# A change to a kernel

A Trainium2 kernel in raw Bass for eight cores. Each change is traced through the code before it is run; then its result is given, and at the end why.

## The inputs

The reference program's inputs, by name, type and shape, before any split over the cores:

~~~text
x: float32 [8, 256, 128]
ctx_512: float32 [8, 1601, 64]
L0_xattn_Wq: float32 [128, 128]
L0_xattn_bq: float32 [128]
L0_xattn_Wk: float32 [64, 128]
L0_xattn_bk: float32 [128]
L0_xattn_Wv: float32 [64, 128]
L0_xattn_bv: float32 [128]
L0_xattn_Wo: float32 [128, 128]
L0_xattn_bo: float32 [128]
L0_ffn_gamma1: float32 [128]
L0_ffn_Wq: float32 [128, 128]
L0_ffn_bq: float32 [128]
L0_ffn_Wdown: float32 [128, 64]
L0_ffn_bdown: float32 [64]
L0_ffn_Wup: float32 [64, 256]
L0_ffn_bup: float32 [256]
L0_ffn_Wo: float32 [128, 128]
L0_ffn_bo: float32 [128]
L0_ffn_gamma2: float32 [128]
L0_ffn_Wg: float32 [128, 8]
L0_ffn_bg: float32 [8]
L0_ffn_We: float32 [8, 128, 128]
L1_xattn_Wq: float32 [128, 1024]
L1_xattn_Wk: float32 [64, 1024]
L1_xattn_Wv: float32 [64, 1024]
L1_xattn_Wo: float32 [1024, 128]
L1_xattn_bo: float32 [128]
L1_ffn_w1: float32 [512, 128]
L1_ffn_conv_w: float32 [512, 1, 3]
L1_ffn_conv_b: float32 [512]
L1_ffn_w2: float32 [128, 512]
L2_xattn_Wq: float32 [128, 128]
L2_xattn_bq: float32 [128]
L2_xattn_Wk: float32 [64, 128]
L2_xattn_bk: float32 [128]
L2_xattn_Wv: float32 [64, 128]
L2_xattn_bv: float32 [128]
L2_ffn_macro_w: float32 [128, 4]
L2_ffn_micro_w: float32 [4, 128, 2]
L2_ffn_gate_w: float32 [8, 128, 256]
L2_ffn_up_w: float32 [8, 128, 256]
L2_ffn_down_w: float32 [8, 256, 128]
L3_xattn_Wq: float32 [128, 128]
L3_xattn_Wkv: float32 [256, 64]
L3_xattn_Wo: float32 [128, 128]
L3_ffn_gate_w: float32 [32, 128]
L3_ffn_gate_bias: float32 [32]
L3_ffn_w_gate: float32 [32, 64, 128]
L3_ffn_w_up: float32 [32, 64, 128]
L3_ffn_w_down: float32 [32, 128, 64]
L3_ffn_sh_gate: float32 [128, 128]
L3_ffn_sh_up: float32 [128, 128]
L3_ffn_sh_down: float32 [128, 128]
~~~

## The kernel

This version passes the check below. Parts that the changes do not touch are left out, as marked.

~~~python
import math
from contextlib import ExitStack
import concourse.bass as bass
from concourse import mybir
F32 = mybir.dt.float32
F16 = mybir.dt.float16
BF16 = mybir.dt.bfloat16
ALU = mybir.AluOpType
ACT = mybir.ActivationFunctionType
AX = mybir.AxisListType
P = 128
CORES = 8
B, S, D, DC, LK = 1, 256, 128, 64, 1601
NT = B * S // P
QT = S // P
# ... lines 16 to 39 left out
        first = last = None
        for k, handle in enumerate(sorted(taken, key=lambda h: h.num)):
            first = handle.num if k == 0 or handle.num != last + 1 else first
            last = handle.num
            runs[first] = last
        for first, last in runs.items():
            nc.gpsimd.sem_clear(range(first, last + 1))
        nc.all_engine_barrier()
    def sem(n):
        handle = stack.enter_context(nc.semaphore(f"{name}_{n}"))
        taken.append(handle)
        return handle
    runs = {}
    stack.callback(clear)
    return sem
class Weights:
    def __init__(self, nc, stack, name, sources, views, room):
        self.tile, self.loads, self.each, start = {}, [], {}, 0
        self.nc, self.stack, self.name, self.sources = nc, stack, name, sources
        self.arrived = stack.enter_context(nc.semaphore(f"{name}_weights"))
        for n, src in sources.items():
            shape, parts = views.get(n, (src.shape, [tuple(slice(None) for _ in src.shape)]))
            words = math.prod(shape[1:])
            tile = room[0:shape[0], start:start + words]
            self.tile[n] = tile if len(shape) == 2 else tile.rearrange("p (a b) -> p a b", a=shape[1])
            self.loads += [(self.tile[n][part], src) for part in parts]
            start += words
        self.all = 16 * len(self.loads)
    def tiles(self, *names):
        return [self.tile[n] for n in names]
    def load_each(self, sp, *names):
        for n in names:
            self.each[n] = self.stack.enter_context(self.nc.semaphore(f"{self.name}_{n}_here"))
            sp.dma_start(self.tile[n], self.sources[n]).then_inc(self.each[n], 16)
    def load_part(self, sp, n, key, part):
        self.each[key] = self.stack.enter_context(self.nc.semaphore(f"{self.name}_{key}_here"))
        sp.dma_start(self.tile[n][:, part, :], self.sources[n][:, part, :]).then_inc(self.each[key], 16)
    def load(self, sp):
        for dst, src in self.loads:
# ... lines 79 to 87 stand in the diff
        self.nc, self.g, self.stats, self.xn = nc, g, sb("stats", [P, NT, 6]), sb("xn", [P, NT, D])
        self.stats_done, self.moments_done, self.std_done = sem("stats_done"), sem("moments_done"), sem("std_done")
        self.rstd_done, self.xn_done, self.turned, self.xnT_done = sem("rstd_done"), sem("xn_done"), sem("xn_turned"), sem("xnT_done")
    def by_vector(self, dve):
        nc, g, stats = self.nc, self.g, self.stats
        for t in range(NT):
            nc.vector.bn_stats(stats[:, t, :], g.x[:, t, :]).then_inc(self.stats_done, 1)
        for t in range(NT):
            dve.wait_ge(self.stats_done, t + 1)
            nc.vector.bn_aggr(g.mv[:, t, :], stats[:, t, :]).then_inc(self.moments_done, 1)
        dve.wait_ge(self.std_done, 1)
        nc.vector.reciprocal(g.rstd[:, :], g.std[:, :]).then_inc(self.rstd_done, 1)
        dve.wait_ge(self.rstd_done, 1)
        for t in range(NT):
            nc.vector.tensor_scalar(self.xn[:, t, :], g.x[:, t, :], g.mv[:, t, 0:1], g.rstd[:, t:t + 1], ALU.subtract, ALU.mult).then_inc(self.xn_done, 1)
    def root(self, act):
        nc, g = self.nc, self.g
        act.wait_ge(self.moments_done, NT)
        nc.scalar.activation(g.std[:, :], g.mv[:, :, 1], ACT.Sqrt, bias=g.cols[:, 0:1]).then_inc(self.std_done, 1)
    def turn(self, pe, bank):
        for t in range(NT):
            pe.wait_ge(self.xn_done, t + 1)
            self.nc.tensor.transpose(bank[:, t * P:(t + 1) * P], self.xn[:, t, :], self.g.ident[:, :]).then_inc(self.turned, 1)
    def turned_out(self, act, bank):
        act.wait_ge(self.turned, NT)
        self.nc.scalar.activation(self.g.xnT[:, 0, :], bank[:, 0:S], ACT.Copy).then_inc(self.xnT_done, 1)
class ExpertSplit:
    PARTS, RAW, MOST = 4, 3, 5
    def __init__(self, nc, g, stack, sem, name, w):
        self.nc = nc
        self.raw = [stack.enter_context(nc.sbuf_tensor(f"{name}_raw_w{k}", [P, self.MOST, P], F32)) for k in range(self.RAW)]
        self.jobs = []
        for parts, n in zip([*g.experts["w16"], [g.experts["sel"]]], ("wg", "wu", "wd", "sel")):
            rows_, chunks = w[n].shape[0], w[n].shape[1]
            for k in range(self.PARTS):
                self.jobs.append((w[n], rows_, slice(k * chunks // self.PARTS, (k + 1) * chunks // self.PARTS), parts))
# ... lines 124 to 149 left out
        before = [k for k in range(job) if len(self.jobs[k][3]) == 2]
# ... lines 151 to 158 left out
def small_attention(nc, g, name, w, ahead, scale, experts, first=None):
    H, DH, HG, W = 16, 8, 4, 32
    G, HV, MROW = H // HG, DH + 1, 0
    N = HG * P
    SB, MB, PB = 2, 3, 4
# ... lines 164 to 167 left out
    WIDTHS = [(0, 512), (512, 512), (1024, 512), (1536, LK - 1536)]
    TAIL = len(WIDTHS) - 1
    with ExitStack() as c:
        sem = semaphores(nc, c, name)
        sb = lambda n, s, d=F32: c.enter_context(nc.sbuf_tensor(f"{name}_{n}", s, d))
        pb = lambda n, s: c.enter_context(nc.psum_tensor(f"{name}_{n}", s, F32))
# ... lines 174 to 187 left out
        warm = sb("warm", [P, 1])
        split = ExpertSplit(nc, g, c, sem, name, experts)
        stage = sb("stage", [DC, LK]) if first else None
        ps_s, ps_m = [pb(f"ps_s{i}", [P, 2 * N]) for i in range(SB)], [pb(f"ps_m{i}", [P, 512]) for i in range(MB)]
        ps_o = pb("ps_o", [P, P])
# ... lines 193 to 213 left out
        timed += [(head - 3, dict(kind="Q1", g=0)), (head - 2.9, dict(kind="QD", g=0))]
# ... lines 215 to 225 left out
        for u in range(G * QT):
# ... lines 227 to 229 left out
            q2 = dict(kind="Q2", **f)
# ... lines 231 to 233 left out
            for i, (j, k) in enumerate(pieces):
                timed.append((window + i * KT / len(pieces), dict(kind="M", j=j, piece=k, first=i == 0, **f)))
# ... lines 236 to 246 left out
        incs = {"S": dict(qk=1, ex=1), "PV": dict(pv=1), "M": dict(mm=1, mr=1), "MF": dict(nm=1), "K": {}, "K0": {}, "KD": {}, "KW": {}, "WS": {}, "V": {}, "QA": {},
                "Q1": dict(mj=1, mf=1), "QD": {}, "Q2": dict(mj=1, mf=1),
                "A": dict(ac=1), "TA": {}, "T": dict(mj=1, mf=1, rc=1), "W": dict(mj=1, mf=1), "O": dict(mj=1, mf=1), "B": {}, "E": {}}
        plan = Plan(timed, incs, dict(qk=0, ex=0, pv=PB, mm=0, mr=0, nm=0, mj=0, mf=1, ac=0, rc=0))
        sides = {(op["kind"], op["u"]): op for op in plan.steps if op["kind"] == "Q2"}
        turns = [op for op in plan.steps if op["kind"] in ("S", "K", "V", "QA")]
        for i, op in enumerate(turns):
            op["slot"], op["prior"] = ps_s[i % SB], turns[i - SB] if i >= SB else None
# ... lines 255 to 266 left out
        lent = [op for op in plan.steps if op["kind"] in ("M", "Q1", "Q2", "T", "W", "O")]
        for i, op in enumerate(lent):
            op["bank"], op["before"] = ps_m[i % MB], lent[i - MB] if i >= MB else None
        turn_bank = ps_m[MB - 1]
        def bank_free(engine, op):
            before = op["before"]
            if before and before["kind"] == "M":
# ... lines 274 to 298 left out
        def _(pe):
# ... lines 300 to 317 left out
            def keep_busy(times, bank=ps_m[1]):
                for k in range(times):
                    nc.tensor.matmul(bank[:, 0:P], g.ones[:, :], g.ones[:, :], start=True, stop=True)
# ... lines 321 to 326 left out
            def turn_back(op, bank, groups):
                taken = g.ident[:, :].rearrange("p (h r) -> p h r", r=W)[:, :, 0:HV]
                for gg in groups:
                    r = nc.tensor.matmul(bank[:, gg * HG * HV:(gg + 1) * HG * HV].rearrange("p (h d) -> p h d", d=HV),
                                         acc[:, gg, op["q"] * P:(op["q"] + 1) * P], taken, start=True, stop=True)
                return r
            def emit(op):
# ... lines 334 to 344 left out
                elif k == "PV":
# ... lines 346 to 353 left out
                    for i, t in enumerate(CHUNKS[op["chunk"]]):
                        n = rows(t)
                        for j in range(HG):
                            h0 = (op["g"] * HG + j) * HV
                            r = nc.tensor.matmul(ps_o[W * j:W * j + HV, 0:P], v[0:n, t, h0:h0 + HV],
                                                 prob[0:n, m % PB, i * N + j * P:i * N + (j + 1) * P], start=t == 0, stop=t == KT - 1)
                    r.then_inc(pv, 1)
                elif k == "M":
# ... lines 362 to 372 left out
                    bank, (k0, n) = op["bank"], WIDTHS[op["piece"]]
                    if op["u"] == 0 and op["piece"] == 0:
                        keep_busy(1, bank)
                    for i in range(HG if op["piece"] == TAIL else 1):
                        r = nc.tensor.matmul(bank[:, i * n:(i + 1) * n], q16[:, op["g"], op["j"] + i, op["q"] * P:(op["q"] + 1) * P],
# ... lines 378 to 400 left out
                elif k == "TA":
                    bank_free(pe, op["last"])
                    pe.wait_ge(ac, (G - 1) * QT)
                    turn_back(op, op["last"]["bank"], range(G - 1))
                elif k in ("Q1", "Q2", "T", "W", "O"):
                    bank_free(pe, op)
                    pe.wait_ge(mf, at(op, "mf", 1))
                    if k == "Q1":
# ... lines 409 to 411 left out
                        r = nc.tensor.matmul(op["bank"][:, 0:S], wq[:, op["g"], :], g.xnT[:, 0, :], start=True, stop=True)
                    elif k == "Q2":
                        pe.wait_ge(nm, at(op, "nm"))
                        for j in range(HG):
                            r = nc.tensor.matmul(op["bank"][MROW:MROW + 1, j * P:(j + 1) * P], negm[:, op["par"], j:j + 1], g.ident16[:, :], start=True, stop=True)
                    elif k == "T":
                        pe.wait_ge(ac, op["u"] + 1)
                        r = turn_back(op, op["bank"], range(G) if op["u"] < G * QT - 1 else [G - 1])
                    elif k == "W":
                        r = nc.tensor.transpose(op["bank"][:, 0:P], on[:, op["q"], :], g.ident[:, :])
                    elif k == "O":
                        weights_here(pe, "wo")
                        r = nc.tensor.matmul(op["bank"][:, 0:D], onT[:, op["q"] * P:(op["q"] + 1) * P], wo[:, :], start=True, stop=True)
# ... lines 425 to 427 left out
        def _(act):
            if first:
# ... lines 430 to 432 left out
                nc.scalar.activation(warm[:, :], g.ones[:, 0:1], ACT.Sqrt)
# ... lines 434 to 469 left out
            def emit(op):
                k = op["kind"]
                if k == "S":
# ... lines 473 to 476 left out
                    nc.scalar.activation(prob[0:n, m % PB, 0:width], op["slot"][0:n, 0:width], ACT.Exp).then_inc(ex, 1)
# ... lines 478 to 492 left out
                elif k == "Q1":
                    act.wait_ge(mj, at(op, "mj"))
                    nc.scalar.activation(qneg[:, :], op["bank"][:, 0:S], ACT.Identity, bias=bqn[:, 0:1], scale=g.cols[:, 9:10]).then_inc(qx, 1)
                    nc.scalar.activation(qf[:, 0, :], op["bank"][:, 0:S], ACT.Identity, bias=bqs[:, 0:1], scale=g.cols[:, 1:2]).then_inc(mf, 1)
                elif k == "QA":
                    nc.scalar.activation(warm[:, :], g.cols[:, 0:1], ACT.Exp)
# ... lines 499 to 502 left out
                elif k == "Q2":
                    act.wait_ge(mj, at(op, "mj"))
                    nc.scalar.activation(q16[MROW:MROW + 1, op["g"], :, op["q"] * P:(op["q"] + 1) * P],
                                         op["bank"][MROW:MROW + 1, 0:N].rearrange("p (j q) -> p j q", j=HG), ACT.Copy).then_inc(mf, 1)
                elif k == "E":
                    split.round(act, op["job"])
                elif k == "A":
                    act.wait_ge(pv, at(op, "pv"))
                    nc.scalar.activation(acc[:, op["g"], op["q"] * P:(op["q"] + 1) * P], ps_o[:, 0:P], ACT.Copy).then_inc(ac, 1)
                    if op["u"] == G * QT - 1:
                        root_ready(nc, g)
                elif k == "W":
                    act.wait_ge(mj, at(op, "mj"))
                    nc.scalar.activation(onT[:, op["q"] * P:(op["q"] + 1) * P], op["bank"][:, 0:P], ACT.Copy).then_inc(mf, 1)
            plan.run(emit)
        @block.vector
        def _(dve):
            dve.sem_inc(mf, 1)
            nc.vector.memset(ps_o[:, :], 0.0).then_inc(out_zeroed, 1)
            if first:
                nc.vector.memset(g.ones[:, :], 1.0).then_inc(ones_made, 1)
# ... lines 524 to 556 left out
            def emit(op):
                k = op["kind"]
                if k == "M":
# ... lines 560 to 562 left out
                    bank, n = op["bank"], WIDTHS[op["piece"]][1]
                    if op["piece"] == TAIL:
                        nc.vector.reduce_max(mx[:, op["par"], :, TAIL], bank[:, 0:HG * n].rearrange("p (j n) -> p j n", n=n), AX.X).then_inc(mr, 1)
                    else:
                        nc.vector.reduce_max(mx[:, op["par"], op["j"], op["piece"]:op["piece"] + 1], bank[:, 0:n], AX.X).then_inc(mr, 1)
# ... lines 568 to 573 left out
                elif k == "MF":
                    dve.wait_ge(mr, at(op, "mr"))
                    if op["u"] >= 2:
                        dve.wait_ge(mj, at(sides["Q2", op["u"] - 2], "mj"))
# ... lines 578 to 582 left out
                elif k == "T":
                    dve.wait_ge(mj, at(op, "mj"))
                    heads = op["bank"][:, 0:H * HV].rearrange("p (h r) -> p h r", r=HV)
# ... lines 586 to 589 left out
                elif k == "O":
# ... lines 591 to 593 left out
                    nc.vector.tensor_tensor(g.x[:, op["q"], :], op["bank"][:, 0:D], g.x[:, op["q"], :], ALU.add).then_inc(mf, 1)
# ... lines 595 to 640 left out
                elif k == "E":
                    split.rest(pool, op["job"])
            plan.run(emit)
def wide_attention(nc, g, name, w, ahead, H, HG, DH, scale, combined, biased):
    G = H // HG
    C1 = DC + 1
    N = HG * S
    PAIR = 2 // HG
    PB, SB, MB = 8, 3, 3
    POOLED = 9
    SV = KT - POOLED + 1
    total = B * G
    with ExitStack() as c:
        sem = semaphores(nc, c, name)
        sb = lambda n, s, d=F32: c.enter_context(nc.sbuf_tensor(f"{name}_{n}", s, d))
        pb = lambda n, s: c.enter_context(nc.psum_tensor(f"{name}_{n}", s, F32))
        wq, wk, wv, bo = w.tiles("wq", "wk", "wv", "bo")
        wo = w.tile["wo"] if combined else None
        bq = w.tile["bq"] if biased else None
        wqk = sb("wqk", [P, H, P])
        bqk = sb("bqk", [1, P]) if biased else None
        wvo = sb("wvo", [P, G, D])
        k_a, k_b, v = g.ctx_a, g.ctx_b, g.ctx_v
        q_a, q_b = sb("q_a", [P, 4, N], F16), sb("q_b", [C1, 4, N], F16)
        mx, negm = sb("mx", [P, QT, HG, NP_]), sb("negm", [P, QT, HG], F16)
        prob = sb("prob", [P, PB, N])
        sum_p, sum_v = sb("sum_p", [P, 2, N]), sb("sum_v", [P, 2, N])
        acc = sb("acc", [P, S])
        warm = sb("warm", [P, 1])
        norm = LayerNorm(nc, g, c, sem, name)
        xbo, rec2 = sb("xbo", [P, S]), sb("rec2", [P, QT])
        ps_s, ps_m = [pb(f"ps_s{i}", [P, 512]) for i in range(SB)], [pb(f"ps_m{i}", [P, 512]) for i in range(MB)]
        ps_o, ps_w = pb("ps_o", [P, 512]), pb("ps_w", [P, 512])
        qk, ex, pv, mm, mr, nm = sem("scores"), sem("exped"), sem("pv"), sem("maxmm"), sem("maxed"), sem("negmax")
        mj, mf, qc = sem("side"), sem("side_free"), sem("q_cast")
# ... lines 676 to 682 stand in the diff
            window = base - KT - LEAD
            f = dict(s=s, g=s % G, par=s % 2, par4=s % 4)
            q1, q2 = dict(kind="Q1", **f), dict(kind="Q2", **f)
            timed += [(window - 4.5, dict(kind="F", **f)), (window - 4, q1), (window - 3, dict(kind="Q1D", **f)), (base - LEAD - 0.1, dict(kind="MF", **f)), (base - LEAD + 0.2, q2)]
            pieces = [(j, q, k) for j in range(HG) for k in range(NP_) for q in range(QT)]
            for i, (j, q, k) in enumerate(pieces):
                timed.append((window + i * KT / len(pieces), dict(kind="M", j=j, q=q, piece=k, first=i == 0, queries=q1, **f)))
            for t in range(KT):
                timed.append((base + t - 3, dict(kind="S", t=t, queries=q2, **f)))
                behind = t + 1 if PAIR == 2 and t % 2 == 0 and t < KT - 1 else t
                timed.append((base + behind + 0.4 + 0.01 * (t % 2), dict(kind="PV", t=t, **f)))
            timed += [(base + KT - 0.4, dict(kind="A", **f)), (base + KT + 1.9, dict(kind="C", **f)),
                      (base + KT + 7.6, dict(kind="N", **f)), (base + KT + 8.9, dict(kind="ND", **f))]
        timed += [(KT * total + 11, dict(kind="O", **f)), (KT * total + 12, dict(kind="OD", **f))]
        assert total == 1 and G == 1
        incs = {"S": dict(qk=1, ex=1), "PV": dict(pv=1), "M": dict(mm=1, mr=1), "MF": dict(nm=1),
# ... lines 699 to 705 stand in the diff
        def _(sp):
            ahead.load(sp)
        @block.tensor
        def _(pe):
            pe.sem_inc(pv, PB)
# ... lines 711 to 718 stand in the diff
                        pe.wait_ge(mf, at(op["queries"], "mf"))
                    pe.wait_ge(ex, at(op, "ex", SB))
                    bank = ps_s[(op["count"]["qk"] - 1) % SB]
                    nc.tensor.matmul(bank[0:n, 0:N], k_a[:, t * P:t * P + n], q_a[:, op["par4"], :], start=True, stop=False)
                    nc.tensor.matmul(bank[0:n, 0:N], k_b[0:C1, t * P:t * P + n], q_b[:, op["par4"], :],
                                     start=False, stop=True).then_inc(qk, 1)
                elif k == "PV":
                    t, n = op["t"], rows(op["t"])
                    m = op["count"]["pv"] - PB - 1
                    if t == 0 and op["count"]["ac"] > 0:
                        pe.wait_ge(ac, at(op, "ac"))
                    pe.wait_ge(ex, at(op, "pv", PB - SB))
                    for j in range(HG):
                        r0 = DC * (t % 2 if PAIR == 2 else j)
                        r = nc.tensor.matmul(ps_o[r0:r0 + DC, 0:S], v[0:n, t, :],
                                             prob[0:n, m % PB, j * S:(j + 1) * S], start=t < PAIR, stop=t >= KT - PAIR)
                    r.then_inc(pv, 1)
                elif k == "M":
                    if op["first"]:
                        pe.wait_ge(mf, at(op["queries"], "mf"))
                    pe.wait_ge(mr, at(op, "mr", MB))
                    k0, n = PIECES[op["piece"]]
                    q0 = op["j"] * S + op["q"] * P
                    r0 = DC * (op["q"] % 2)
                    nc.tensor.matmul(ps_m[(op["count"]["mm"] - 1) % MB][:, 0:n], q_a[r0:r0 + DC, op["par4"], q0:q0 + P],
                                     g.ctx_hi[r0:r0 + DC, k0:k0 + n], start=True, stop=True).then_inc(mm, 1)
                elif k in ("F", "Q1", "Q2", "N", "O"):
                    pe.wait_ge(mf, at(op, "mf", 1))
                    if k == "F":
                        for j in range(HG):
                            h = op["g"] * HG + j
                            r = nc.tensor.matmul(ps_w[:, j * DC:(j + 1) * DC], wq[:, h, :], wk[:, h, :], start=True, stop=True)
                            if combined:
                                r = nc.tensor.matmul(ps_w[0:DC, 2 * DC + j * D:2 * DC + (j + 1) * D], wv[:, h, :], wo[:, h, :], start=True, stop=True)
                        if biased:
                            r = nc.tensor.matmul(ps_w[0:1, 2 * DC:3 * DC], bq[:, :], wk[:, 0, :], start=True, stop=True)
                    elif k == "Q1":
                        pe.wait_ge(norm.xnT_done, 1)
                        for j in range(HG):
                            if biased:
                                nc.tensor.matmul(ps_w[:, j * S:(j + 1) * S], bqk[:, :], g.ones2[0:1, :], start=True, stop=False)
                            r = nc.tensor.matmul(ps_w[:, j * S:(j + 1) * S], wqk[:, op["g"] * HG + j, :], g.xnT[:, 0, :],
                                                 start=not biased, stop=True)
                    elif k == "Q2":
                        pe.wait_ge(nm, at(op, "nm"))
                        for j in range(HG):
                            for q in range(QT):
                                c0 = j * S + q * P
                                r = nc.tensor.matmul(ps_w[DC:C1, c0:c0 + P], negm[:, q, j:j + 1], g.ident16[:, :], start=True, stop=True)
                    elif k == "N":
                        pe.wait_ge(sv, op["s"] * SV + 2 * SV)
                        for q in range(QT):
                            r = nc.tensor.matmul(ps_w[:, q:q + 1], sum_v[:, op["par"], q * P:(q + 1) * P], g.ones[:, 0:1], start=True, stop=True)
                    elif k == "O":
                        pe.wait_ge(ac, at(op, "ac"))
                        for q in range(QT):
# ... lines 775 to 781 stand in the diff
            plan.run(emit)
        @block.scalar
# ... lines 784 to 790 stand in the diff
            def emit(op):
                k = op["kind"]
                if k == "S":
                    t, n = op["t"], rows(op["t"])
                    act.wait_ge(qk, at(op, "qk"))
                    act.wait_ge(pv, at(op, "qk"))
                    st = op["s"]
                    if t >= PB:
                        act.wait_ge(sp_, st * POOLED + (POOLED + t - PB + 1))
                    elif t + KT - PB < POOLED:
                        act.wait_ge(sp_, st * POOLED + (t + KT - PB + 1))
                    else:
                        act.wait_ge(sv, st * SV + (t + KT - PB - POOLED + 1))
                    m = op["count"]["qk"] - 1
                    nc.scalar.activation(prob[0:n, m % PB, :], ps_s[m % SB][0:n, 0:N], ACT.Exp).then_inc(ex, 1)
                elif k == "F":
                    act.wait_ge(mj, at(op, "mj"))
                    if combined:
                        for j in range(HG):
                            nc.scalar.activation(wvo[j * DC:j * DC + DC, op["g"], :], ps_w[0:DC, 2 * DC + j * D:2 * DC + (j + 1) * D], ACT.Copy)
                    if biased:
                        nc.scalar.activation(bqk[:, :].rearrange("p (k c) -> p k c", k=2), ps_w[0:1, None, 2 * DC:3 * DC].broadcast_to([1, 2, DC]),
                                             ACT.Copy, scale=scale)
                    heads = slice(op["g"] * HG, (op["g"] + 1) * HG)
                    nc.scalar.activation(wqk[:, heads, :].rearrange("p h (k c) -> p h k c", k=2),
                                         ps_w[:, 0:HG * DC].rearrange("p (h c) -> p h c", h=HG)[:, :, None, :].broadcast_to([P, HG, 2, DC]),
                                         ACT.Copy, scale=scale).then_inc(mf, 1)
                    norm.turned_out(act, ps_o)
# ... lines 819 to 824 stand in the diff
                elif k == "A":
                    act.wait_ge(pv, at(op, "pv"))
                    nc.scalar.activation(acc[:, :], ps_o[:, 0:S], ACT.Copy).then_inc(ac, 1)
            plan.run(emit)
            root_ready(nc, g)
        @block.vector
        def _(dve):
            dve.sem_inc(mr, MB)
# ... lines 833 to 840 stand in the diff
                    t, n = op["t"], rows(op["t"])
                    m = op["count"]["pv"] - PB - 1
                    dve.wait_ge(ex, at(op, "pv", PB - SB))
                    dst = sum_v[0:n, op["par"], :]
                    if t == POOLED + 1:
                        nc.vector.tensor_tensor(dst, prob[:, (m - 1) % PB, :], prob[:, m % PB, :], ALU.add).then_inc(sv, 2)
                    else:
                        dve.wait_ge(sv, op["s"] * SV + (t - POOLED + SV))
                        nc.vector.tensor_tensor(dst, dst, prob[0:n, m % PB, :], ALU.add).then_inc(sv, 1)
                elif k == "C":
                    dve.wait_ge(sp_, op["s"] * POOLED + 2 * POOLED)
                    dve.wait_ge(sv, op["s"] * SV + 2 * SV - 1)
                    dst = sum_v[:, op["par"], :]
                    nc.vector.tensor_tensor(dst, dst, sum_p[:, op["par"], :], ALU.add).then_inc(sv, 1)
                elif k == "M":
                    if op["first"] and op["count"]["nm"] > 0:
                        dve.wait_ge(nm, at(op, "nm"))
                    dve.wait_ge(mm, at(op, "mm"))
                    n = PIECES[op["piece"]][1]
                    nc.vector.reduce_max(mx[:, op["q"], op["j"], op["piece"]:op["piece"] + 1],
                                         ps_m[(op["count"]["mm"] - 1) % MB][:, 0:n], AX.X).then_inc(mr, 1)
                elif k == "MF":
                    dve.wait_ge(mr, at(op, "mr"))
                    nc.vector.tensor_reduce(negm[:, :, :], mx[:, :, :, :], AX.X, ALU.max, negate=True).then_inc(nm, 1)
                elif k == "Q1D":
# ... lines 866 to 871 stand in the diff
                elif k == "OD":
                    dve.wait_ge(mj, at(op, "mj"))
                    dve.wait_ge(mf, at(op, "mf", 1))
                    for q in range(QT):
                        r = nc.vector.scalar_tensor_tensor(g.x[:, q, :], ps_out[q][:, 0:D], rec2[:, q:q + 1], xbo[:, q * D:(q + 1) * D],
                                                           ALU.mult, ALU.add)
                    r.then_inc(mf, 1)
            plan.run(emit)
        @block.gpsimd
        def _(pool):
            pool.sem_inc(sp_, POOLED)
            def emit(op):
                if op["kind"] == "PV" and 0 < op["t"] < POOLED:
                    m = op["count"]["pv"] - PB - 1
                    pool.wait_ge(ex, at(op, "pv", PB - SB))
                    dst = sum_p[:, op["par"], :]
                    if op["t"] == 1:
                        if op["s"] >= 2:
                            pool.wait_ge(sv, op["s"] * SV)
                        nc.gpsimd.tensor_tensor(dst, prob[:, (m - 1) % PB, :], prob[:, m % PB, :], ALU.add).then_inc(sp_, 2)
                    else:
                        pool.wait_ge(sp_, op["s"] * POOLED + (op["t"] + POOLED))
                        nc.gpsimd.tensor_tensor(dst, dst, prob[:, m % PB, :], ALU.add).then_inc(sp_, 1)
            plan.run(emit)
def folded_attention(nc, g, name, w, ahead, scale):
    H, HG = 16, 2
    G = H // HG
    C1 = DC + 1
    N = HG * S
    SB, MB, PB = 2, 2, 6
    CHUNKS = [list(range(2 * c, min(2 * c + 2, KT))) for c in range(-(-KT // 2))]
    NCH = len(CHUNKS)
    SUMS = NCH
    with ExitStack() as c:
        sem = semaphores(nc, c, name)
        sb = lambda n, s, d=F32: c.enter_context(nc.sbuf_tensor(f"{name}_{n}", s, d))
        pb = lambda n, s: c.enter_context(nc.psum_tensor(f"{name}_{n}", s, F32))
# ... lines 909 to 916 left out
        warm = sb("warm", [P, 1])
        ps_s, ps_m = [pb(f"ps_s{i}", [P, 2 * N]) for i in range(SB)], [pb(f"ps_m{i}", [P, 512]) for i in range(MB)]
        ps_o, ps_w = pb("ps_o", [P, 512]), pb("ps_w", [P, 512])
# ... lines 920 to 926 left out
        for s in range(G):
# ... lines 928 to 930 left out
            q1, q2 = dict(kind="Q1", **f), dict(kind="Q2", **f)
            timed += [(window - 3, q1), (window - 2.9, dict(kind="Q1D", **f)), (base - LEAD - 0.1, dict(kind="MF", **f)), (base - LEAD + 0.2, q2)]
            pieces = [(j, q, k) for j in range(HG) for k in range(NP_) for q in range(QT)]
            for i, (j, q, k) in enumerate(pieces):
                timed.append((window + i * KT / len(pieces), dict(kind="M", j=j, q=q, piece=k, first=i == 0, queries=q1, **f)))
# ... lines 936 to 940 left out
        incs = {"H": {}, "S": dict(qk=1, ex=1), "PV": dict(pv=1), "M": dict(mm=1, mr=1), "MF": dict(nm=1),
                "Q1": dict(mj=1, mf=1, qc=1), "Q1D": {}, "Q2": dict(mj=1, mf=1), "A": dict(ac=1),
                "N": dict(mj=1, mf=1), "O": dict(mj=1, mf=1, xs=QT * HG)}
        plan = Plan(timed, incs, dict(qk=0, ex=SB, pv=PB, mm=0, mr=MB, nm=0, mj=0, mf=1, qc=0, ac=0, xs=0))
# ... lines 945 to 953 left out
        def _(pe):
            pe.sem_inc(pv, PB)
            def keep_busy():
                nc.tensor.matmul(ps_s[1][:, 0:512], g.ctx_a[:, 0:P], g.ctx_a[:, 0:512], start=True, stop=True)
            for k in range(4):
                keep_busy()
            for t in range(NT):
                pe.wait_ge(xn_done, t + 1)
                nc.tensor.transpose(ps_o[:, t * P:(t + 1) * P], xn[:, t, :], g.ident[:, :]).then_inc(turned, 1)
            def emit(op):
                k = op["kind"]
                if k == "S":
# ... lines 966 to 968 left out
                    slot = ps_s[(op["count"]["qk"] - 1) % SB]
                    for i, t in enumerate(CHUNKS[op["chunk"]]):
                        n, bank = rows(t), slice(i * N, (i + 1) * N)
                        nc.tensor.matmul(slot[0:n, bank], g.ctx_a[:, t * P:t * P + n], q_a[:, op["par4"], :], start=True, stop=False)
                        r = nc.tensor.matmul(slot[0:n, bank], g.ctx_b[0:C1, t * P:t * P + n], q_b[:, op["par4"], :], start=False, stop=True)
                    r.then_inc(qk, 1)
                elif k == "PV":
# ... lines 976 to 979 left out
                    for i, t in enumerate(CHUNKS[op["chunk"]]):
                        n = rows(t)
                        for j in range(HG):
                            r = nc.tensor.matmul(ps_o[DC * j:DC * j + DC, 0:S], g.ctx_v[0:n, t, :],
                                                 prob[0:n, m % PB, i * N + j * S:i * N + (j + 1) * S], start=t == 0, stop=t == KT - 1)
                    r.then_inc(pv, 1)
                elif k == "M":
                    if op["first"]:
                        pe.wait_ge(qc, at(op["queries"], "qc"))
                    pe.wait_ge(mr, at(op, "mr", MB))
                    k0, n = PIECES[op["piece"]]
                    q0 = op["j"] * S + op["q"] * P
                    nc.tensor.matmul(ps_m[(op["count"]["mm"] - 1) % MB][:, 0:n], q_a[:, op["par4"], q0:q0 + P],
# ... lines 993 to 995 left out
                elif k in ("Q1", "Q2", "N", "O"):
                    pe.wait_ge(mf, at(op, "mf", 1))
                    if k == "Q1":
# ... lines 999 to 1003 left out
                    elif k == "Q2":
# ... lines 1005 to 1009 left out
                    elif k == "N":
                        pe.wait_ge(sp_, (op["s"] + 1) * SUMS)
                        for q in range(QT):
                            for j in range(HG):
                                c0 = j * S + q * P
                                r = nc.tensor.matmul(ps_w[:, q * HG + j:q * HG + j + 1], total[:, op["par"], c0:c0 + P], g.ones[:, 0:1], start=True, stop=True)
# ... lines 1016 to 1023 left out
        def _(act):
# ... lines 1025 to 1027 left out
            nc.scalar.activation(warm[:, :], g.ones[:, 0:1], ACT.Exp)
            act.wait_ge(turned, NT)
            nc.scalar.activation(g.xnT[:, 0, :], ps_o[:, 0:S], ACT.Copy).then_inc(xnT_done, 1)
            def emit(op):
                k = op["kind"]
                if k == "S":
# ... lines 1034 to 1040 left out
                    nc.scalar.activation(prob[0:n, m % PB, 0:width], ps_s[m % SB][0:n, 0:width], ACT.Exp).then_inc(ex, 1)
                elif k == "Q1":
                    act.wait_ge(mj, at(op, "mj"))
                    nc.scalar.activation(q_a[:, op["par4"], :], ps_w[:, 0:N], ACT.Copy).then_inc(qc, 1)
                elif k == "Q2":
                    act.wait_ge(mj, at(op, "mj"))
                    nc.scalar.activation(q_b[DC:C1, op["par4"], :], ps_w[DC:C1, 0:N], ACT.Copy).then_inc(mf, 1)
                elif k == "A":
# ... lines 1049 to 1051 left out
                    nc.scalar.activation(acc[:, op["par"], :], ps_o[:, 0:S], ACT.Copy).then_inc(ac, 1)
# ... lines 1053 to 1059 left out
        def _(dve):
            dve.sem_inc(mr, MB)
# ... lines 1062 to 1075 left out
            def emit(op):
                k = op["kind"]
                if k == "M":
# ... lines 1079 to 1082 left out
                    nc.vector.reduce_max(mx[:, op["q"], op["j"], op["piece"]:op["piece"] + 1],
                                         ps_m[(op["count"]["mm"] - 1) % MB][:, 0:n], AX.X).then_inc(mr, 1)
# ... lines 1085 to 1129 left out
def head_mix_ffn(nc, g, name, w, ahead, next_scale):
# ... lines 1131 to 1133 left out
    with ExitStack() as c:
        sem = semaphores(nc, c, name)
        sb = lambda n, s, d=F32: c.enter_context(nc.sbuf_tensor(f"{name}_{n}", s, d))
        pb = lambda n, s, d=F32: c.enter_context(nc.psum_tensor(f"{name}_{n}", s, d))
# ... lines 1138 to 1151 left out
        ps_t, ps_q, ps_u, ps_y = ([pb(f"ps_{n}{k}", [P, 512]) for k in range(2)] for n in "tquy")
        att = lambda t: ps_u[t][:, D:3 * D]
        o_raw = lambda t: ps_u[t][:, D:2 * D]
# ... lines 1155 to 1184 left out
        def _(pe):
            pe.wait_ge(w.arrived, w.all)
            nc.tensor.matmul(ps_q[0][:, 0:2 * D], wdT[:, :], wup[:, :], start=True, stop=True).then_inc(folded, 1)
            nc.tensor.matmul(ps_q[1][:, 0:C3], g.ones[0:1, :], brow[:, :], start=True, stop=False)
# ... lines 1189 to 1210 left out
            def outputs(t):
                pe.wait_ge(o_done, t + 1)
                nc.tensor.transpose(ps_u[t][:, 0:P], o[:, t, :], g.ident[:, :]).then_inc(o_turned, 1)
                nc.tensor.matmul(ps_y[t][:, 0:D], g.ones[0:1, :], bo[:, :], start=True, stop=False)
# ... lines 1215 to 1217 left out
                nc.tensor.transpose(ps_u[t][:, 0:P], z2[:, t, :], g.ident[:, :]).then_inc(z2_turned, 1)
# ... lines 1219 to 1231 left out
        def _(act):
# ... lines 1233 to 1240 left out
            def exponents(t):
                act.wait_ge(centred, t + 1)
                nc.scalar.activation(eatt[:, t, :], att(t), ACT.Exp, scale=DH ** -0.5).then_inc(exp_done, 1)
                nc.scalar.activation(e_here(t), att(t)[:, POOLED[t] * H:], ACT.Exp, scale=DH ** -0.5).then_inc(exp_done, 1)
# ... lines 1245 to 1258 left out
            def turned_out(t):
                act.wait_ge(o_turned, t + 1)
                nc.scalar.activation(oT[:, t, :], ps_u[t][:, 0:P], ACT.Copy).then_inc(oT_done, 1)
# ... lines 1262 to 1275 left out
            nc.scalar.activation(z2T[:, 0, :], ps_u[0][:, 0:P], ACT.Copy, scale=gamma2[:, 0:1]).then_inc(z2T_done, 1)
# ... lines 1277 to 1279 left out
            for t in range(NT):
                act.wait_ge(ntop_done, t + 1)
                nc.scalar.activation(eg[:, t, :], lraw[:, t, :], ACT.Exp, bias=ntop[:, t:t + 1], accum_out=gsum[:, t:t + 1]).then_inc(eg_done, 1)
# ... lines 1283 to 1300 left out
        def _(dve):
# ... lines 1302 to 1375 left out
            nc.vector.tensor_scalar(z2T[:, 1, :], ps_u[1][:, 0:P], gamma2[:, 0:1], None, ALU.mult).then_inc(z2T_done, 1)
# ... lines 1377 to 1398 left out
def conv_ffn(nc, g, name, w, ahead):
    F = 512
    FC = F // P
    HF = FC // 2
    with ExitStack() as c:
        sem = semaphores(nc, c, name)
        sb = lambda n, s, d=F32: c.enter_context(nc.sbuf_tensor(f"{name}_{n}", s, d))
        pb = lambda n, s, d=F32: c.enter_context(nc.psum_tensor(f"{name}_{n}", s, d))
        wt = w.tiles("w1", "w2")
        convw, convb = w.tiles("convw", "convb")
        stats, sized = sb("stats", [P, NT, 6]), sb("sized", [P, F])
        wa = [sb(f"wa{k}", [P, F]) for k in range(2)]
        wb = [sb(f"wb{k}", [P, F], BF16) for k in range(2)]
        wsum, wmean, wscale = sb("wsum", [P, 2]), sb("wmean", [P, 2]), sb("wscale", [P, 2])
        z, za, zi = sb("z", [P, QT, D]), sb("za", [P, QT, D]), sb("zi", [P, QT, D], BF16)
        amax, inv, scl, diag = sb("amax", [P, QT]), sb("inv", [P, QT]), sb("scl", [P, QT]), sb("diag", [P, QT, P])
        xiT, invb = sb("xiT", [P, S], BF16), sb("invb", [P, S])
        hd, y0, y1 = sb("hd", [P, FC, S + 2]), sb("y0", [P, FC, S]), sb("y1", [P, FC, S])
        y2, hs = sb("y2", [P, FC, S]), sb("hs", [P, FC, S])
        part, amax2, inv2, scl2, back2 = (sb("part", [P, 2, QT]), sb("amax2", [P, QT]), sb("inv2", [P, QT]), sb("scl2", [P, QT]),
                                          sb("back2", [P, QT]))
        ha, hi, hiT = sb("ha", [P, QT, 2, HF * P]), sb("hi", [P, QT, F], BF16), sb("hiT", [P, QT, FC, P], BF16)
        identb = sb("identb", [P, P], BF16)
        ps_b, ps_h, ps_u, ps_y = pb("ps_b", [P, 512]), pb("ps_h", [P, 1024]), pb("ps_u", [P, 1024]), pb("ps_y", [P, 512])
        ps_v = [pb(f"ps_v{q}", [P, 1024], BF16) for q in range(QT)]
        ps_t, ps_d = ps_v[0], (ps_y, ps_b)
        stats_done, moments_done, std_done, rstd_done = sem("stats_done"), sem("moments_done"), sem("std_done"), sem("rstd_done")
        sized_up, mean_mm, means_done, tern = sem("sized_up"), sem("mean_mm"), sem("means_done"), [sem(f"ternary{k}") for k in range(2)]
        identb_done, quant_step, diag_done, zi_done = sem("identb_done"), sem("quant_step"), sem("diag_done"), sem("zi_done")
        turned, xiT_done, invb_done, up, deq_done = sem("turned"), sem("xiT_done"), sem("invb_done"), sem("up"), sem("deq_done")
        convw_done = sem("convw_done")
        middle, first_tap, last_tap, shaped, back = sem("middle"), sem("first_tap"), sem("last_tap"), sem("shaped"), sem("back")
        parts, quant2_step, hi_done, turned2, hiT_done = sem("parts"), sem("quant2_step"), sem("hi_done"), sem("turned2"), sem("hiT_done")
        down, added = sem("down"), sem("added")
        block = c.enter_context(nc.Block())
        @block.sync
        def _(sp):
# ... lines 1436 to 1445 stand in the diff
                r = nc.tensor.transpose(ps_t[:, q * P:(q + 1) * P], zi[:, q, :], identb[:, :])
            r.then_inc(turned, 1)
            pe.wait_ge(diag_done, QT)
            for q in range(QT):
                r = nc.tensor.matmul(ps_b[:, q * P:(q + 1) * P], g.ones[:, :], diag[:, q, :], start=True, stop=True)
            r.then_inc(turned, 1)
            pe.wait_ge(xiT_done, 1)
            pe.wait_ge(tern[0], 3)
            for f in range(FC):
                nc.tensor.matmul(ps_h[:, f * S:(f + 1) * S], wb[0][:, f * P:(f + 1) * P], xiT[:, :], start=True, stop=True).then_inc(up, 1)
            fill_pause(nc, g, ps_u, 16)
            for f in range(FC):
                pe.wait_ge(shaped, f + 1)
                for q in range(QT):
                    c0 = f // HF * 512 + q * HF * P + f % HF * P
                    r = nc.tensor.transpose(ps_u[:, c0:c0 + P], hs[:, f, q * P:(q + 1) * P], g.ident[:, :])
                r.then_inc(back, 1)
            pe.wait_ge(invb_done, 1)
            fill_pause(nc, g, ps_b, 12)
            for q in range(QT):
                pe.wait_ge(hi_done, q + 1)
                for f in range(FC):
                    r = nc.tensor.transpose(ps_v[q][:, f * P:(f + 1) * P], hi[:, q, f * P:(f + 1) * P], identb[:, :])
                r.then_inc(turned2, 1)
            pe.wait_ge(tern[1], 3)
            for q in range(QT):
                pe.wait_ge(hiT_done, q + 1)
                for f in range(FC):
                    r = nc.tensor.matmul(ps_d[q][:, 0:D], hiT[:, q, f, :], wb[1][:, f * D:(f + 1) * D], start=f == 0, stop=f == FC - 1)
                r.then_inc(down, 1)
        @block.scalar
        def _(act):
            def magnitudes(k):
                act.wait_ge(w.arrived, w.all)
                if k == 1:
# ... lines 1481 to 1501 left out
            nc.scalar.activation(hiT[:, 0, :, :].rearrange("p f s -> p (f s)"), ps_v[0][:, 0:F], ACT.Copy).then_inc(hiT_done, 1)
            act.wait_ge(turned2, 2)
            nc.scalar.activation(hiT[:, 1, :, :].rearrange("p f s -> p (f s)"), ps_v[1][:, 0:F], ACT.Copy).then_inc(hiT_done, 1)
            root_ready(nc, g)
        @block.vector
        def _(dve):
# ... lines 1508 to 1548 left out
            nc.vector.tensor_scalar(wmean[:, :], ps_y[:, 0:2], 1.0 / (F * D), 1e-5, ALU.mult, ALU.max).then_inc(means_done, 1)
# ... lines 1550 to 1571 left out
            for k in range(2):
                dve.wait_ge(back, HF * (k + 1))
                nc.vector.tensor_reduce(part[:, k, :], ps_u[:, k * 512:(k + 1) * 512].rearrange("p (q f) -> p q f", q=QT), AX.X, ALU.max,
# ... lines 1575 to 1578 left out
            src = ps_u[:, :].rearrange("p (k q f) -> p q k f", k=2, q=QT)
# ... lines 1580 to 1592 left out
def expert_ffn(nc, g, name, w, ahead, NF, FE, shared, routing, beside):
# ... lines 1594 to 1601 left out
    with ExitStack() as c:
        sem = semaphores(nc, c, name)
        sb = lambda n, s, d=F32: c.enter_context(nc.sbuf_tensor(f"{name}_{n}", s, d))
        pb = lambda n, s, d=F32: c.enter_context(nc.psum_tensor(f"{name}_{n}", s, d))
# ... lines 1606 to 1614 left out
        warm = sb("warm", [P, 1])
        norm = LayerNorm(nc, g, c, sem, name)
        ps_g, ps_u, ps_c = ([pb(f"ps_{n}{k}", [P, 512]) for k in range(2)] for n in "guc")
        ps_o, ps_l, ps_k = pb("ps_o", [P, 512]), pb("ps_l", [P, 512]), ps_c[1]
# ... lines 1619 to 1629 left out
        def _(pe):
            pe.sem_inc(down, HB)
            def products(bank, weights, cc, parts, first, last):
                for k, (a, b) in enumerate(((0, 0), (1, 0), (0, 1))):
                    r = nc.tensor.matmul(bank, weights[a][:, cc, :], parts[b], start=first and k == 0, stop=last and k == 2)
                return r
            def gate_up(n):
# ... lines 1637 to 1639 left out
                products(ps_u[n % 2][:, 0:S], w16[1], n, z, True, True).then_inc(ins, 1)
            norm.turn(pe, ps_o)
# ... lines 1642 to 1656 left out
            for slot in range(NC + LAG):
# ... lines 1658 to 1665 left out
                if 0 <= m < NC:
                    pe.wait_ge(split, m + 3)
                    products(ps_o[:, 0:S], w16[2], m, [h1[:, m % HB, :], h2[:, m % HB, :]], m == 0, m == NC - 1).then_inc(down, 1)
            pe.wait_ge(o_out, 1)
            for q in range(QT):
                r = nc.tensor.transpose(ps_o[:, q * P:(q + 1) * P], oT[:, q * P:(q + 1) * P], g.ident[:, :])
            r.then_inc(o_turned, 1)
        @block.scalar
        def _(act):
# ... lines 1675 to 1679 left out
            nc.scalar.activation(warm[:, :], g.ones[:, 0:1], ACT.Sigmoid)
            norm.turned_out(act, ps_o)
# ... lines 1682 to 1702 left out
            nc.scalar.activation(oT[:, :], ps_o[:, 0:S], ACT.Copy, scale=1 / WS).then_inc(o_out, 1)
# ... lines 1704 to 1713 left out
        def _(dve):
# ... lines 1715 to 1718 left out
            def gated():
# ... lines 1720 to 1722 left out
                nc.vector.tensor_tensor(su[:, n, :], sg[:, n % 2, :], ps_u[n % 2][:, 0:S], ALU.mult).then_inc(su_done, 1)
# ... lines 1724 to 1745 left out
            xb = g.xb[:, 0, :]
            nc.vector.tensor_tensor(xb, ps_o[:, 0:S], xb, ALU.add).then_inc(added, 1)
# ... lines 1748 to 1826 left out
def network(nc, a, out):
    with ExitStack() as c:
# ... lines 1829 to 1831 left out
        g.xb = g.x[:, :, :].rearrange("p (b q) d -> p b (q d)", q=QT)
# ... lines 1833 to 1835 left out
        g.ident, g.ones = sb("ident", [P, P]), sb("ones", [P, P])
# ... lines 1837 to 1879 left out
def laid_out(inputs):
# ... lines 1881 to 1959 left out
    a["f3.before"] = np.broadcast_to(np.tril(np.ones((8, 8), np.float32), -1), (P, 8, 8))
# ... lines 1961 to 1969 left out
        for core in range(CORES):
# ... lines 1971 to 1980 left out
~~~

## The check

Each version is built for the chip and then run in the instruction-level simulator with its race detector on. The run must end, and the outputs must be finite and agree with the reference within bounds. A version can fail by a data race, a semaphore race, a deadlock, NaN or inf, wrong values, a read of memory that it has not written, or a refusal by the build. The simulator fills memory that was never written with NaN and refuses most reads of bytes that still belong to an earlier tile.

## Change 1, to the kernel above

~~~diff
--- before.py
+++ after.py
@@ -79,9 +79,9 @@
             sp.dma_start(dst, src).then_inc(self.arrived, 16)
 def root_ready(nc, g):
     nc.scalar.activation(g.root[:, :], g.cols[:, 0:1], ACT.Sqrt)
-def fill_pause(nc, g, bank, n):
+def fill_pause(nc, g, bank, n, columns=P):
     for _ in range(n):
-        nc.tensor.matmul(bank[:, 0:P], g.ones[:, :], g.ones[:, :], start=True, stop=True)
+        nc.tensor.matmul(bank[:, 0:columns], g.ones[:, :], g.ones[:, 0:columns], start=True, stop=True)
 class LayerNorm:
     def __init__(self, nc, g, stack, sem, name):
         sb = lambda n, s: stack.enter_context(nc.sbuf_tensor(f"{name}_{n}", s, F32))
@@ -676,7 +676,6 @@
         ac = sem("acc_out")
         sp_, sv = sem("sum_pool"), sem("sum_vector")
         LEAD = 8
-        PAUSE = {"F": 4, "Q1": 4, "Q2": 3}
         timed = []
         for s in range(total):
             base = KT * s
@@ -699,7 +698,7 @@
                 "Q1": dict(mj=1, mf=1, qc=1), "Q1D": {}, "Q2": dict(mj=1, mf=1), "A": dict(ac=1),
                 "N": dict(mj=1, mf=1), "ND": {}, "C": {}, "O": dict(mj=1, mf=1), "OD": {}, "F": dict(mj=1, mf=1)}
         plan = Plan(timed, incs, dict(qk=0, ex=SB, pv=PB, mm=0, mr=MB, nm=0, mj=0, mf=1, qc=0, ac=0))
-        bo_mm, bo_added, ps_x = sem("bias_made"), sem("bias_added"), ps_m[MB - 1]
+        bo_mm, bo_added, ps_x = sem("bias_made"), sem("bias_added"), ps_o
         ps_out = ps_s[0:QT]
         block = c.enter_context(nc.Block())
         @block.sync
@@ -711,8 +710,10 @@
             pe.wait_ge(w.arrived, w.all)
             def emit(op):
                 k = op["kind"]
-                if k in PAUSE or k == "M":
-                    fill_pause(nc, g, ps_s[0], PAUSE.get(k, 4 if op.get("first") else 1))
+                if k == "M":
+                    fill_pause(nc, g, ps_s[0], 4 if op["first"] else 1, P // 2)
+                elif k == "Q2":
+                    fill_pause(nc, g, ps_s[0], 3)
                 if k == "S":
                     t, n = op["t"], rows(op["t"])
                     if t == 0:
@@ -775,7 +776,9 @@
                             r = nc.tensor.matmul(ps_out[q][:, 0:D], acc[:, q * P:(q + 1) * P], wvo[:, 0, :], start=True, stop=True)
                     r.then_inc(mj, 1)
                     if k == "F":
+                        fill_pause(nc, g, ps_s[0], 2)
                         norm.turn(pe, ps_o)
+                    elif k == "Q1":
                         for q in range(QT):
                             r = nc.tensor.matmul(ps_x[:, q * D:(q + 1) * D], g.ones[0:1, :], bo[:, :], start=True, stop=True)
                         r.then_inc(bo_mm, 1)
@@ -784,7 +787,6 @@
         def _(act):
             act.sem_inc(ex, SB)
             norm.root(act)
-            nc.scalar.activation(warm[:, :], g.ones[:, 0:1], ACT.Exp)
             if not combined:
                 act.wait_ge(w.arrived, w.all)
                 nc.scalar.activation(wvo[:, 0, :], wv[:, 0, :], ACT.Copy)
@@ -819,6 +821,7 @@
                 elif k == "Q1":
                     act.wait_ge(mj, at(op, "mj"))
                     nc.scalar.activation(q_a[:, op["par4"], :], ps_w[:, 0:N], ACT.Copy).then_inc(qc, 1)
+                    nc.scalar.activation(warm[:, :], g.ones[:, 0:1], ACT.Exp)
                 elif k == "Q2":
                     act.wait_ge(mj, at(op, "mj"))
                     nc.scalar.activation(q_b[DC:C1, op["par4"], :], ps_w[DC:C1, 0:N], ACT.Copy).then_inc(mf, 1)
@@ -833,8 +836,6 @@
             dve.sem_inc(mf, 1)
             dve.sem_inc(sv, SV)
             norm.by_vector(dve)
-            dve.wait_ge(bo_mm, 1)
-            nc.vector.tensor_tensor(xbo[:, :], ps_x[:, 0:S], g.xb[:, 0, :], ALU.add).then_inc(bo_added, 1)
             def emit(op):
                 k = op["kind"]
                 if k == "PV" and op["t"] > POOLED:
@@ -866,6 +867,8 @@
                     dve.wait_ge(qc, at(op, "qc"))
                     nc.vector.scalar_tensor_tensor(q_b[0:DC, op["par4"], :], q_a[0:DC, op["par4"], :], g.cols[0:DC, 5:6],
                                                    ps_w[0:DC, 0:N], ALU.mult, ALU.add).then_inc(mf, 1)
+                    dve.wait_ge(bo_mm, 1)
+                    nc.vector.tensor_tensor(xbo[:, :], ps_x[:, 0:S], g.xb[:, 0, :], ALU.add).then_inc(bo_added, 1)
                 elif k == "ND":
                     dve.wait_ge(mj, at(op, "mj"))
                     nc.vector.reciprocal(rec2[:, :], ps_w[:, 0:QT]).then_inc(mf, 1)
@@ -1436,10 +1439,10 @@
             ahead.load(sp)
         @block.tensor
         def _(pe):
-            fill_pause(nc, g, ps_u, 8)
+            fill_pause(nc, g, ps_u, 3)
             pe.wait_ge(sized_up, 2)
             nc.tensor.matmul(ps_y[:, 0:2], g.ones[:, :], wsum[:, :], start=True, stop=True).then_inc(mean_mm, 1)
-            fill_pause(nc, g, ps_u, 10)
+            fill_pause(nc, g, ps_u, 2)
             pe.wait_ge(identb_done, 1)
             pe.wait_ge(zi_done, 1)
             for q in range(QT):
~~~

### Trace

1. The hunks, in order.
 - `fill_pause` gains `columns=P`, which sets the output width and the width of the moving `g.ones` slice.
 - `wide_attention` loses the `PAUSE` dict.
 - `ps_x` becomes `ps_o` instead of `ps_m[2]` (MB = 3).
 - PE emit: fills go before M (4 or 1, 64 columns) and before Q2 (3), into `ps_s[0]`; those before F and Q1 are gone.
 - PE tail: F gets 2 fills and then `norm.turn`; the bias product into `ps_x` with `bo_mm` moves from F to Q1.
 - ACT: the `warm` Exp moves from the start of the block into Q1, after the `qc` copy.
 - DVE: the wait on `bo_mm` and the write of `xbo` move from before the emit loop into Q1D, after its `mf` increment.
 - `conv_ffn`: fills into `ps_u` go from 8 to 3 and from 10 to 2.

2. `fill_pause`. With `columns=64` the matmul has stationary `g.ones[:, :]` [128,128], moving `g.ones[:, 0:64]` and output `bank[:, 0:64]`, which is [128,64] fp32, 256 bytes in one bank. Shapes agree. Callers that pass four arguments keep 128 columns, so their instruction is unchanged.

3. Names in the PE emit. Does anything still read `PAUSE`? Its only other uses were in the two replaced lines. Does `op["first"]` exist on every M? Each is built with `first=i == 0`. The chain is now `if M / elif Q2`, followed by a separate `if k == "S"`, so M and Q2 still reach their own branches.

4. Fills into `ps_s[0]`: can one overwrite live scores? KT = ceil(1601/128) = 13 and total = 1, so base = 0 and window = 0 - 13 - 8 = -21. F is at -25.5, Q1 at -25, Q1D at -24, and M runs from -21 to below -8. MF is at -8.1, Q2 at -7.8, and the first S at -3. With the steps taken in time order, all fills precede the first S on the one PE queue, where the Trainium skill states that matmuls start and complete in program order. S then uses `start=True`. Nothing reads the filled bytes; `ps_out` is written with `start=True` at O, long afterwards.

5. PE tail for F. `r.then_inc(mj, 1)` comes before the branch, so `r` is still F's last product. Then two fills, then `norm.turn(pe, ps_o)`, whose two transposes wait for `xn_done` 1 and 2. DVE raises these in `by_vector`, which needs `std_done` from ACT's `norm.root`, placed before ACT's emit. DVE waits for nothing from F there. No cycle.

6. PE tail for Q1, and the new sharing of `ps_o`. The transposes write `ps_o[:, 0:256]`; ACT reads them in `turned_out` after `turned` >= 2 and raises `xnT_done`. The bias product overwrites the same columns. Can it overtake ACT's read? Q1 begins with `pe.wait_ge(norm.xnT_done, 1)`, outside the `biased` condition, and that increment sits on the reading activation. The read is finished, so neither the bytes nor the bank are contested.

7. The bias product itself: for q = 0 and 1 the stationary is `g.ones[0:1, :]` [1,128], the moving operand `bo[:, :]`, and the output `ps_o[:, q*128:(q+1)*128]`. `bo` is covered by `pe.wait_ge(w.arrived, w.all)` ahead of the emit loop. The second `start=True` clears written-bits of the whole bank, but each product is a single matmul with nothing added later, so the data stays. `r` is rebound after Q1's `mj`, and `bo_mm` is incremented once, at q = 1.

8. DVE at Q1D. It waits for `mj` and `qc`, writes `q_b`, raises `mf`, and then waits `bo_mm` >= 1. PE issues the bias right after Q1's `mj` with no intervening wait, so `bo_mm` cannot depend on DVE work after that point. Could PE be stuck earlier on DVE? Q1 waits for F's `mf`, raised by ACT, and for `xnT_done`, raised by ACT after `turned`; both depend only on `by_vector`, already issued. The wait closes. The add has one PSUM input, `ps_o`, and one SBUF input, `g.xb`, both legal for VectorE, and writes SBUF `xbo`.

9. Is the add's read of `ps_o` safe from PV? No line waits on `bo_added`. PV at t = 0 writes `ps_o[0:64, 0:256]` with `start=True`, and has no `ac` wait there because that count is 0. Its wait is `pe.wait_ge(ex, at(op, "pv", PB - SB))`. The chain backwards: `ex` comes from an Exp after `qk`; `qk` comes from S, preceded on the PE queue by Q2. Q2 on PE waits `nm`, raised by DVE's MF at -8.1.
 MF stands after Q1D's add on DVE, with every M reduction between them. The Trainium skill gives VectorE a strict FIFO and says that an op does not start until the pipe of the one before has emptied. Thus `nm` arriving at PE implies that the add has finished reading. The skill warns that the flush is no data-visibility fence for a read-after-write; this is a write after a read, through a semaphore and many ops later. The first PV cannot overtake it.

10. `xbo` to its consumer: `OD` reads `xbo[:, q*D:(q+1)*D]` on DVE with no wait on `bo_added`, so the read-after-write warning matters. After the add, M reductions raise `mr`; PE waits for `mr` before later M pieces and raises `mm`, on which DVE waits. More round trips follow through `nm`, N and O's `mj`. The add and OD are thus separated by semaphore round trips, not by queue order alone.

11. The former place, `ps_m[2]`: the third M piece now finds a bank never lent to the bias. Its reader is the reduction counted by `mr`, seeded with MB = 3, so the piece may go at once. The first M still waits for Q1's `mf`, raised after `qc`, so `q_a` is written.

12. Counts of `mf`: DVE seed 1, ACT at F, DVE at Q1D, ACT at Q2, DVE at ND and OD. The moved add raises only `bo_added`, so these totals and their order are unaltered. `bo_mm` keeps one incrementer and one waiter.

13. ACT: the moved Exp reads `g.ones[:, 0:1]` and writes `warm`, which nothing in the function reads. It follows the instruction carrying `qc`, and loses no increment or wait. `norm.root`, the `wvo` copy and F do not need it; a table load is placed before each function that needs one.

14. `conv_ffn`: fewer writes of `ps_u[:, 0:128]`. The waits on `sized_up`, `identb_done` and `zi_done` remain. Nothing printed reads those fill values: the 16 later fills and then the transposes of `hs` overwrite the columns, and the transposes' readers wait for `back`.

15. Weighing: no fault was found. The riskiest new access is DVE's read of `ps_o` as `ps_x` beside PV's first write to it; `pe.wait_ge(nm, at(op, "nm"))` in Q2 closes it, since MF follows the add on DVE. The opposite edge is closed by `pe.wait_ge(norm.xnT_done, 1)`. The forecast is a pass, with small doubt over how the race detector credits in-order completion on VectorE.

Verdict before the run: it passes the check (chance of passing: 93 in 100).

### Result

The version passed the check.

## Why change 1 passed

A near version failed with a data race:

~~~text
PsumBankConflict: PSUM bank conflict (core 0): PE WRITE(a2_ps_m2) and the earlier DVE READ(a2_ps_m2) both use PSUM bank 5, partitions 0-31, and nothing orders them: the earlier instruction is DVE instruction #456 and engine PE is only synchronized with DVE instructions through #455.
Prior Instruction I-4653 : DVE TensorTensor wait:S[a2_bias_made]>=1 out=[dt.float32@a2_xbo_set:[[256, 128], [1, 256]]] in=[dt.float32@a2_ps_m2_set:[[512, 128], [1, 256]], dt.float32@x_sb_set:[[256, 128], [1, 256]]] op=AluOpType.add  update:S[a2_bias_added]++1
[cut]
~~~

From that version to this one:

~~~diff
--- before.py
+++ after.py
@@ -699,5 +699,5 @@
                 "N": dict(mj=1, mf=1), "ND": {}, "C": {}, "O": dict(mj=1, mf=1), "OD": {}, "F": dict(mj=1, mf=1)}
         plan = Plan(timed, incs, dict(qk=0, ex=SB, pv=PB, mm=0, mr=MB, nm=0, mj=0, mf=1, qc=0, ac=0))
-        bo_mm, bo_added, ps_x = sem("bias_made"), sem("bias_added"), ps_m[MB - 1]
+        bo_mm, bo_added, ps_x = sem("bias_made"), sem("bias_added"), ps_o
         ps_out = ps_s[0:QT]
         block = c.enter_context(nc.Block())
~~~

The riskiest access is the moved VectorE add, which reads `ps_x` after Q1D's `.then_inc(mf, 1)`. The first M waits for that `mf` and for a seeded `mr`, so its waits say nothing about the add.

In the near version `ps_x` was `ps_m[MB - 1]`, that is `ps_m[2]`. `mr` is seeded with MB = 3, so the third M piece may write that bank without waiting for any reduction. The message fits this: PE writes `a2_ps_m2`, nothing orders that write after the read by DVE #456, the add waiting on `a2_bias_made`, and PE is synchronized only through #455. The part shown does not name the M piece; the code gives it, since later pieces in that bank wait for a reduction that follows the add. That is likely the `mf` instruction, which the message does not name.

In the kernel before the change the add stood ahead of the emit loop, so the later `mf` on the same queue covered it.

Here `ps_x` is `ps_o`, whose next writer is the first PV. PV waits for `ex`, which needs `qk` from S, which follows Q2 on PE, and Q2 has `pe.wait_ge(nm, at(op, "nm"))`. MF raises `nm` after the add on DVE. Before the add, `pe.wait_ge(norm.xnT_done, 1)` keeps the bias product behind ACT's read.

The deciding rule comes from the message: accesses by two engines to one PSUM bank and partitions must be ordered. The PSUM skill page agrees. The check runs in the simulator; no chip run is shown.

The trace in hindsight. The forecast was right. Step 9 decided it, following PV back through `ex`, `qk` and Q2's `nm` to MF; step 11 noted that the third M piece now meets a bank never lent to the bias.

Step 8 is false in "It waits for `mj` and `qc`": Q1D waits for `qc` alone, which ACT raises after its own wait on `mj`, so the order still holds. It is also false, read literally, in "both depend only on `by_vector`": F's `mf` comes from ACT after `act.wait_ge(mj, at(op, "mj"))`, so it also needs PE's F products. No cycle results.

Step 9 gives PV's first write as `ps_o[0:64, 0:256]`, which is the whole of it only for HG = 1; with HG = 2 the second head writes partitions 64 to 127 too, behind the same wait. Step 9 also overstates "an op does not start until the pipe of the one before has emptied": the VectorE page adds that a next op that is not held starts earlier. The message's "through #455" shows the checker crediting DVE by instruction count, and the pass settles step 15's doubt for the checker only.

Step 14 rests partly on left-out readers of `ps_u`.

To carry over. When a read of a borrowed PSUM bank moves behind the increment that used to cover it, find the bank's next access by another engine and check that its wait reaches that read itself, or a later compute instruction or drain on the read's engine; a seeded count such as `mr` = MB lets the first users of the banks through at once.
